# A change to a kernel

A Trainium2 kernel in raw Bass. Each change is traced through the code before it is run; then its result is given, and at the end why.

## The inputs

From the reference program:

~~~python
kernel_name = 'mk_adj_preln_d2_adj_r2_ce2e62'
_drawn_inputs = setup_inputs
def setup_inputs(seed: int=0):
    np.random.seed(seed)
    _w = jnp.asarray
    def _rec_inputs():
        import jax
        import jax.numpy as jnp
        _gk = jax.random.key(seed)
        x = -0.0005207 + 1.001 * jax.random.normal(jax.random.fold_in(_gk, 1), (4096, 128), jnp.float32)
        _w = (1.0 + jnp.arange(4096, dtype=jnp.float32)) ** (-0.5)
        _w = _w / _w.mean()
        _pij = jnp.clip(0.00195312 * _w[:, None] * _w[None, :], 0.0, 1.0)
        _a = jax.random.uniform(jax.random.fold_in(_gk, 2), (4096, 4096)) < _pij
        _a = jnp.logical_or(_a, jnp.eye(4096, dtype=bool))
        _af = _a.astype(jnp.float32)
        _af = _af * jax.random.uniform(jax.random.fold_in(_gk, 3), (4096, 4096), jnp.float32, 0.05, 1)
        adj = _af
        return (x, adj)
    x, adj = _rec_inputs()
    def _L0_gnn_setup():
        import jax, jax.numpy as jnp
        import numpy as np
        N = 8192
        IN_DIM = 128
        OUT_DIM = 128
        def _message(X, A, W):
            deg = jnp.sum(A, axis=1, keepdims=True)
            A_norm = A / jnp.where(deg > 0, deg, 1.0)
            return A_norm @ X @ W
        key = jax.random.key(seed)
        k1, k2, k3, k4 = jax.random.split(key, 4)
        X = jax.random.normal(k1, (N, IN_DIM), dtype=jnp.float32)
        A = jax.random.uniform(k2, (N, N), dtype=jnp.float32)
        W_in = jax.random.normal(k3, (IN_DIM, OUT_DIM), dtype=jnp.float32) / np.sqrt(IN_DIM)
        W_out = jax.random.normal(k4, (IN_DIM, OUT_DIM), dtype=jnp.float32) / np.sqrt(IN_DIM)
        return {'X': X, 'A': A, 'W_in': W_in, 'W_out': W_out}
    _L0_gnn_all = _L0_gnn_setup()
    _L0_gnn_in = {k: v for k, v in _L0_gnn_all.items() if k in ('W_in', 'W_out')}
    del _L0_gnn_all
    def _L1_gnn_setup():
        import jax, jax.numpy as jnp
        import numpy as np
        N = 8192
        U = 128
        AVG_DEGREE = 32
        key = jax.random.key(seed)
        kx, ka, kw = jax.random.split(key, 3)
        x = jax.random.normal(kx, (N, U), dtype=jnp.float32)
        adj = (jax.random.uniform(ka, (N, N)) < AVG_DEGREE / N).astype(jnp.float32)
        W = jax.random.normal(kw, (U, U), dtype=jnp.float32) * 0.05
        b = jnp.zeros((U,), dtype=jnp.float32)
        return {'x': x, 'adj': adj, 'W': W, 'b': b}
    _L1_gnn_all = _L1_gnn_setup()
    _L1_gnn_in = {k: v for k, v in _L1_gnn_all.items() if k in ('W', 'b')}
    del _L1_gnn_all
    return {'x': x, 'adj': adj, 'L0_gnn_W_in': _L0_gnn_in['W_in'], 'L0_gnn_W_out': _L0_gnn_in['W_out'], 'L1_gnn_W': _L1_gnn_in['W'], 'L1_gnn_b': _L1_gnn_in['b']}
def setup_inputs(seed=0):
    import zlib
    import numpy as np
    out = dict(_drawn_inputs(seed))
    spreads = {'L1_gnn_b': (0.0, 0.1)}
    factors = {}
    for name, (base, spread) in spreads.items():
        noise = np.random.default_rng([zlib.crc32(name.encode()), seed]).standard_normal(out[name].shape)
        drawn = base * np.exp(spread * noise) if base else spread * noise
        out[name] = jnp.asarray(drawn.astype(out[name].dtype))
    for name, factor in factors.items():
        out[name] = (out[name] * factor).astype(out[name].dtype)
    return out
~~~

## The kernel

This version passes the check below. Parts that the changes do not touch are left out, as marked.

~~~python
from contextlib import ExitStack
import concourse.bass as bass
from concourse import mybir
F32, F32R = mybir.dt.float32, mybir.dt.float32r
ACT = mybir.ActivationFunctionType
ALU = mybir.AluOpType
AX = mybir.AxisListType
N = 4096
D = 128
P = 128
NQ, R = 4, 32
SPAN = 1024
HALF = 512
ITERS = N // SPAN
NCX = SPAN // P
C = N // P
STRIPS = HALF // R
QCOLS = SPAN // NQ
PIECES = 2 * C // NCX
UPP = 4
UNITS = PIECES * UPP
PASS_UNITS = ITERS * UNITS
SLOTS = 4
TDEPTH = 4
SLOT_OF = (0, 2, 3, 1)
LEAD = 2
DVE_NORMS = (0, 4)
WHOLE = UNITS // 2
LOAD = 16 * NQ
EPS = 1e-5
def blocks_after(u):
    return (u - 1,) * (u > 0) + (u,) * (u == UNITS - 1)
def gnn_kernel(nc, x, adj, w_in, w_out, w_sage, bias, out):
    ctx = ExitStack()
    with ctx:
        def sb(name, shape, dt=F32):
            return ctx.enter_context(nc.sbuf_tensor(name, shape, dt))
        def bank(name):
            return ctx.enter_context(nc.psum_tensor(name, [P, HALF], F32))
        def sem(name):
            return ctx.enter_context(nc.semaphore(name))
        raw = sb("raw", [P, SLOTS, STRIPS * QCOLS])
        turned = sb("turned", [P, TDEPTH, 2, HALF])
        high = sb("high", [P, 4, HALF], F32R)
        low = sb("low", [P, 4, HALF], F32R)
        h_full = sb("h_full", [P, C, D])
        h_high = sb("h_high", [P, C, D], F32R)
        h_low = sb("h_low", [P, C, D], F32R)
        y_full = sb("y_full", [P, C // 2, D])
        y_high = sb("y_high", [P, C // 2, D], F32R)
        y_low = sb("y_low", [P, C // 2, D], F32R)
        x2 = sb("x2", [P, C, D])
# ... lines 53 to 78 left out
        half_sum = [bank("half_sum0"), bank("half_sum1")]
# ... lines 80 to 90 left out
        slot_in = [sem(f"slot_in{i}") for i in range(SLOTS)]
        unit_turned = sem("unit_turned")
# ... lines 93 to 95 left out
        unit_used = sem("unit_used")
        natural_used = sem("natural_used")
# ... lines 98 to 101 left out
        project_read = sem("project_read")
# ... lines 103 to 108 left out
        x_added = sem("x_added")
        x_scaled = sem("x_scaled")
# ... lines 111 to 113 left out
        y_ready = sem("y_ready")
        swish_ready = sem("swish_ready")
        sum_ready = sem("sum_ready")
        stored = sem("stored")
        block = ctx.enter_context(nc.Block())
        def turned_slot(unit):
            return unit % TDEPTH
        def natural_block(b):
            return raw[:, 2 * (b // 4 % 2) + 1, SPAN * (b % 4):SPAN * (b % 4 + 1)]
        def split_free(ps, unit):
            return unit - 1 if ps == 0 else unit - 3
        def splits(ps, v, u):
            before = ps * PASS_UNITS + v * UNITS + u
            return before if ps == 0 or (ps == 1 and isinstance(v, int) and v == 0 and u < WHOLE) else before - WHOLE
        def splits_of_kind(ps, v, u):
            before = ps * (PASS_UNITS // 2) + v * (UNITS // 2) + u // 2
            return before if ps == 0 else before - WHOLE // 2
        def whole_unit(ps, v, u):
            return ps == 1 and isinstance(v, int) and v == 0 and u < WHOLE
        def wait_unless_none(eng, sem_, value):
            if not isinstance(value, int) or value > 0:
                eng.wait_ge(sem_, value)
        def load_x_spans(eng, at, spans):
            for k in spans:
                for q in range(NQ):
                    r0 = SPAN * k + QCOLS * q
                    eng.dma_start(x_rows[at][R * q:R * (q + 1), NCX * k:NCX * (k + 1), :],
                                  x[r0:r0 + QCOLS, :].rearrange("(c r) d -> r c d", r=R)).then_inc(x_in[k], 16)
        @block.sync
        def _(sp):
            def load_turned(e, v, slot):
                h, k = divmod(e, C // NCX)
                for q in range(NQ):
                    src = adj[bass.ds(v * SPAN + h * HALF, HALF), SPAN * k + QCOLS * q:SPAN * k + QCOLS * (q + 1)]
                    sp.dma_start(raw[R * q:R * (q + 1), slot, :].rearrange("p (g x) -> p g x", g=STRIPS),
                                 src.rearrange("(g s) x -> s g x", s=R)).then_inc(slot_in[slot], 16)
            def load_natural(i, v):
                e, part = divmod(i, 2)
                k, hh = divmod(e, 2)
                dst = raw[:, 2 * (e % 2) + 1, 2 * SPAN * part:2 * SPAN * (part + 1)]
                for q in (1, 2, 3, 0):
                    r0 = SPAN * k + QCOLS * q + P * hh + 2 * R * part
                    src = adj[r0:r0 + 2 * R, bass.ds(v * SPAN, SPAN)]
                    sp.dma_start(dst[R * q:R * (q + 1), :].rearrange("p (j x) -> p j x", j=2),
                                 src.rearrange("(j r) x -> r j x", r=R)).then_inc(natural_in[i % SLOTS], 16)
            def load_x(at, spans):
                load_x_spans(sp, at, spans)
            def pass0(v, first=None):
                for e in range(PIECES):
                    n = v * PIECES + e
                    if not isinstance(n, int) or n >= 2:
                        sp.wait_ge(unit_turned, (n - 1) * UPP)
                    load_turned(e, v, 2 * (e % 2))
                    for i in (2 * e, 2 * e + 1):
                        if first is not None and e == 0:
                            load_x(0, (2 + i,))
                        wait_unless_none(sp, natural_used, v * C + 2 * i - 6)
                        load_natural(i, v)
                    if first is not None and e == 0:
                        first()
            def store(v, g):
                sp.wait_ge(sum_ready, v * 2 + g + 1)
                for q in range(NQ):
                    sp.dma_start(out[bass.ds(v * SPAN + QCOLS * q + P * g, P), :].rearrange("(j r) d -> r j d", r=R),
                                 x2[R * q:R * (q + 1), bass.ds(v * NCX + 4 * g, 4), :]).then_inc(stored, 16)
            def later_pass(ps, v, stores):
                for e in range(PIECES):
                    if ps == 1 and isinstance(v, int) and v == 0 and e < SLOTS:
                        if e == 0:
                            sp.wait_ge(unit_turned, PASS_UNITS - UPP)
                        elif e == 1:
                            sp.wait_ge(natural_used, ITERS * C - 4)
                            load_x(1, range(C // NCX))
                            sp.wait_ge(unit_turned, PASS_UNITS)
                        elif e == 2:
                            sp.wait_ge(natural_used, ITERS * C)
                        else:
                            sp.wait_ge(x_added, C)
                    else:
                        sp.wait_ge(unit_turned, ps * PASS_UNITS + v * UNITS + (e - 3) * UPP)
                    load_turned(e, v, SLOT_OF[e % SLOTS])
                    if stores and e == 6:
                        store(v - 1, 0)
                        store(v - 1, 1)
            def load_weights():
                for dst, src in ((w_in_sb, w_in), (w_out_sb, w_out), (w_sage_sb, w_sage)):
                    sp.dma_start(dst[:, :], src).then_inc(w_loaded, 16)
                for j in range(4):
                    sp.dma_start(bias_row[:, j, :], bias.rearrange("(a d) -> a d", a=1)).then_inc(w_loaded, 16)
            load_x(0, (0, 1))
            pass0(0, load_weights)
# ... lines 205 to 211 left out
            store(ITERS - 1, 1)
            sp.wait_ge(stored, 2 * ITERS * LOAD)
        @block.vector
        def _(dve):
            steps = [0]
            def step(ins):
                steps[0] += 1
                ins.then_inc(dve_step, 1)
            def settle():
                dve.wait_ge(dve_step, steps[0])
            def turn(ps, v, u):
                unit = ps * PASS_UNITS + v * UNITS + u
                e, w = divmod(u, UPP)
                if ps == 0:
                    slot, loads = 2 * (e % 2), v * (PIECES // 2) + e // 2 + 1
                else:
                    slot = SLOT_OF[e % SLOTS]
                    loads = (ITERS * PIECES // 2 * (slot % 2 == 0)
                             + ((ps - 1) * ITERS + v) * (PIECES // SLOTS) + e // SLOTS + 1)
                if w == 0:
                    dve.wait_ge(slot_in[slot], loads * LOAD)
                wait_unless_none(dve, unit_used, unit - TDEPTH + 1)
                src = raw[:, slot, :].rearrange("p (g x) -> p g x", g=STRIPS)[:, :, 64 * w:64 * (w + 1)]
                dst = turned[:, turned_slot(u), :, :].rearrange("p c (g s) -> p g c s", s=R)
                nc.vector.transpose(dst, src).then_inc(unit_turned, 1)
            def split_low(ps, v, u):
                unit = ps * PASS_UNITS + v * UNITS + u
                dve.wait_ge(high_ready, splits(ps, v, u) + 1)
                wait_unless_none(dve, unit_used, split_free(ps, unit))
                t = turned[:, turned_slot(u), :, :]
                if ps == 0:
                    nc.vector.tensor_tensor(low[:, 0:2, :], t, high[:, 0:2, :].bitcast(F32),
                                            ALU.subtract).then_inc(low_ready, 1)
                else:
                    nc.vector.tensor_tensor(low[:, u % 4, :], t[:, 1, :], high[:, u % 4, :].bitcast(F32),
                                            ALU.subtract).then_inc(low_ready, 1)
            def stage_half(v, h):
                dve.wait_ge(unit_used, v * UNITS + (h + 1) * (UNITS // 2))
                if h == 0:
                    wait_unless_none(dve, project_done, v * 4)
                nc.vector.tensor_copy(stage[:, 0, :, 2 * h:2 * h + 2, :].rearrange("p c q s -> p q c s"),
                                      half_sum[h][:, :].rearrange("p (q c s) -> p q c s", q=2, s=R)
                                      ).then_inc(half_staged, 1)
            def keep_project(v, g):
                dve.wait_ge(project_done, v * 4 + g + 1)
                dst = (x2 if g < 2 else p2)[:, :, :].rearrange("p c d -> p (c d)")
                nc.vector.tensor_copy(dst[:, bass.ds(v * SPAN + (g % 2) * HALF, HALF)],
                                      project[g % 2][:, :]).then_inc(project_read, 1)
            def split_natural(v, b):
                dve.wait_ge(row_summed, v * C + b + 1)
                nc.vector.tensor_tensor(nat_low[:, b % 2, :], natural_block(b), nat_high[:, b % 2, :].bitcast(F32),
                                        ALU.subtract).then_inc(nat_low_ready, 1)
            def turn_ahead(ps, v, u):
                turn(ps, *((v, u) if u < UNITS else (v + 1, u - UNITS)))
# ... lines 266 to 278 left out
                    if u in hooks:
                        hooks[u]()
            def moments(src, call):
                g, side = call % ITERS, call % 2
                for j in range(NCX):
                    step(nc.vector.bn_stats(stats[:, j, :], src[:, NCX * g + j, :]))
                settle()
                for j in range(NCX):
                    step(nc.vector.bn_aggr(mean_var[:, j, :], stats[:, j, :]))
                settle()
                if call >= 2:
                    dve.wait_ge(h_written, call - 1)
                nc.vector.tensor_scalar(var[:, side, :], mean_var[:, :, 1], EPS, None, ALU.add).then_inc(var_ready, 1)
            def norm_scale(src, call):
                g, side = call % ITERS, call % 2
                dve.wait_ge(std_ready, call + 1)
                step(nc.vector.reciprocal(inv_std[:, side, :], std[:, side, :]))
                settle()
                if call not in DVE_NORMS:
                    nc.vector.scalar_tensor_tensor(out=shift[:, side, :], in0=mean_var[:, :, 0], scalar=-1.0,
                                                   in1=inv_std[:, side, :], op0=ALU.mult, op1=ALU.mult
                                                   ).then_inc(scale_ready, 1)
                    return
                if call == ITERS:
                    dve.wait_ge(unit_used, PASS_UNITS)
                    dve.wait_ge(natural_used, ITERS * C)
                for j in range(NCX):
                    ins = nc.vector.tensor_scalar(h_full[:, NCX * g + j, :], src[:, NCX * g + j, :],
                                                  mean_var[:, j, 0:1], inv_std[:, side, j:j + 1],
                                                  ALU.subtract, ALU.mult)
                ins.then_inc(scale_ready, 1)
                dve.wait_ge(scale_ready, call + 1)
            def first_moments(g):
                dve.wait_ge(x_in[g], LOAD)
                moments(x_rows[0], g)
            def second_norm(g):
                blocks = range(NCX * g, NCX * (g + 1))
                if g == 0:
                    dve.wait_ge(x_in[g], 2 * LOAD)
                    for c in blocks:
                        nc.vector.scalar_tensor_tensor(out=x2[:, c, :], in0=x2[:, c, :], scalar=inv_deg[:, 0, c:c + 1],
                                                       in1=x_rows[1][:, c, :], op0=ALU.mult, op1=ALU.add
                                                       ).then_inc(x_added, 1)
                dve.wait_ge(x_added, NCX * (g + 1))
                dve.wait_ge(project_read, 4 * (g + 1))
                for c in blocks:
                    step(nc.vector.scalar_tensor_tensor(out=x2[:, c, :], in0=p2[:, c, :], scalar=inv_deg[:, 1, c:c + 1],
                                                        in1=x2[:, c, :], op0=ALU.mult, op1=ALU.add))
                settle()
                moments(x2, ITERS + g)
                norm_scale(x2, ITERS + g)
            def split_bias():
                dve.wait_ge(bias_high_ready, 1)
                nc.vector.tensor_tensor(bias_low[:, :], bias_row[:, 0, :], bias_parts[0:1, 0, :].bitcast(F32),
                                        ALU.subtract).then_inc(bias_low_ready, 1)
            nc.vector.memset(ones[:, :].bitcast(F32), 1.0).then_inc(ones_set, 1)
            first_moments(0)
            norm_scale(x_rows[0], 0)
# ... lines 337 to 341 left out
            def next_norm():
                norm_scale(x_rows[0], 2)
                first_moments(3)
            pass0(0, None, {0: next_norm, 2: lambda: norm_scale(x_rows[0], 3), 18: split_bias})
            with dve.Fori(1, ITERS) as v:
                pass0(v, v - 1)
            dve.wait_ge(row_summed, ITERS * C)
            dve.wait_ge(high_ready, PASS_UNITS)
            step(nc.vector.tensor_reduce(deg[:, 0, :], row_part[:, :].rearrange("p (v c) -> p c v", c=C),
# ... lines 351 to 361 left out
            settle()
            nc.vector.reciprocal(inv_deg[:, :, :], deg[:, :, :]).then_inc(deg_ready, 1)
            dve.wait_ge(deg_ready, 1)
            second_norm(0)
            turn(1, 0, 2)
            turn(1, 0, 3)
            second_norm(1)
            def keep_last(z):
                keep_project(ITERS - 1, 2 * z)
                keep_project(ITERS - 1, 2 * z + 1)
            def finish_y(v):
                for g in range(2):
                    dve.wait_ge(y_high_ready, v * 2 + g + 1)
                    nc.vector.tensor_tensor(y_low[:, bass.ds(v * 4 + 2 * g, 2), :],
                                            small[:, g, 0:2 * D].rearrange("p (c d) -> p c d", d=D),
                                            y_high[:, bass.ds(v * 4 + 2 * g, 2), :].bitcast(F32),
                                            ALU.subtract).then_inc(y_ready, 1)
            def finish_out(v):
                for g in range(2):
                    dve.wait_ge(swish_ready, v * 2 + g + 1)
                    place = x2[:, bass.ds(v * NCX + 4 * g, 4), :]
                    nc.vector.tensor_tensor(place, small[:, g, :].rearrange("p (c d) -> p c d", d=D), place,
                                            ALU.add).then_inc(sum_ready, 1)
            def later_pass(ps, v, finish, turned_before=LEAD, hooks={}, last=False):
                for u in range(UNITS):
                    if u % 2 == 0 and not whole_unit(ps, v, u):
                        split_low(ps, v, u)
                    if u + LEAD >= turned_before and not (last and u + LEAD >= UNITS):
                        turn_ahead(ps, v, u + LEAD)
                    if finish is not None and u == 10:
                        finish()
                    if u in hooks:
                        hooks[u]()
# ... lines 395 to 405 left out
        def _(pool):
            def low_parts(ps, v, hooks={}):
                for u in range(1, UNITS, 2):
                    if u in hooks:
                        hooks[u]()
                    if whole_unit(ps, v, u):
                        continue
                    unit = ps * PASS_UNITS + v * UNITS + u
                    pool.wait_ge(high_ready, splits(ps, v, u) + 1)
                    wait_unless_none(pool, unit_used, split_free(ps, unit))
                    if ps == 0:
                        nc.gpsimd.tensor_tensor(low[:, 2:4, :], turned[:, turned_slot(u), :, :],
                                                high[:, 2:4, :].bitcast(F32), ALU.subtract).then_inc(pool_low_ready, 1)
                        pool.wait_ge(row_summed, v * C + u + 1)
                        nc.gpsimd.tensor_tensor(nat_low[:, u % 2, :], natural_block(u),
                                                nat_high[:, u % 2, :].bitcast(F32),
                                                ALU.subtract).then_inc(pool_nat_low_ready, 1)
                    else:
                        nc.gpsimd.tensor_tensor(low[:, u % 4, :], turned[:, turned_slot(u), 1, :],
                                                high[:, u % 4, :].bitcast(F32), ALU.subtract).then_inc(pool_low_ready, 1)
            def low_h(call):
                pool.wait_ge(h_high_ready, call + 1)
                group = slice(NCX * (call % ITERS), NCX * (call % ITERS + 1))
                nc.gpsimd.tensor_tensor(h_low[:, group, :], h_full[:, group, :], h_high[:, group, :].bitcast(F32),
                                        ALU.subtract).then_inc(h_ready, 1)
            def add_x(g):
                pool.wait_ge(x_in[g], 2 * LOAD)
                if g == ITERS - 1:
                    pool.wait_ge(project_read, 4 * ITERS - 2)
                for c in range(NCX * g, NCX * (g + 1)):
                    nc.gpsimd.tensor_scalar(x2[:, c, :], x2[:, c, :], inv_deg[:, 0, c:c + 1], 0.0,
                                            ALU.mult, ALU.add).then_inc(x_scaled, 1)
                pool.wait_ge(x_scaled, NCX * g)
                group = slice(NCX * g, NCX * (g + 1))
                nc.gpsimd.tensor_tensor(x2[:, group, :], x2[:, group, :], x_rows[1][:, group, :],
                                        ALU.add).then_inc(x_added, NCX)
            low_h(0)
            low_parts(0, 0, {3: lambda: low_h(1), 5: lambda: low_h(2), 9: lambda: low_h(3)})
            with pool.Fori(1, ITERS) as v:
                low_parts(0, v)
            pool.wait_ge(deg_ready, 1)
            for g in range(1, ITERS):
                pool.wait_ge(x_added, NCX)
                add_x(g)
                if g >= 2:
                    low_h(ITERS + g - 2)
            low_h(2 * ITERS - 2)
            low_h(2 * ITERS - 1)
            for ps in (1, 2):
                low_parts(ps, 0)
                with pool.Fori(1, ITERS) as v:
                    low_parts(ps, v)
        @block.scalar
        def _(act):
            def split_high(ps, v, u):
                if whole_unit(ps, v, u):
                    return
                unit = ps * PASS_UNITS + v * UNITS + u
                act.wait_ge(unit_turned, unit + 1)
                wait_unless_none(act, unit_used, split_free(ps, unit))
                t = turned[:, turned_slot(u), :, :]
                if ps == 0:
                    h, c = divmod(2 * u, C)
                    for j in range(2):
                        ins = nc.scalar.activation(
                            high[:, 2 * (u % 2) + j, :], t[:, j, :], ACT.Copy,
                            accum_out=col_part[:, bass.ds(v * 2 * C + h * C + c + j, 1)])
                    ins.then_inc(high_ready, 1)
                else:
                    nc.scalar.activation(high[:, u % 4, :], t[:, 1, :], ACT.Copy).then_inc(high_ready, 1)
            def sum_rows(v, b):
                if b % 2 == 0:
                    act.wait_ge(natural_in[b // 2 % SLOTS], (v * (C // 2 // SLOTS) + b // 8 + 1) * LOAD)
                wait_unless_none(act, natural_used, v * C + b - 1)
                nc.scalar.activation(nat_high[:, b % 2, :], natural_block(b), ACT.Copy,
                                     accum_out=row_part[:, bass.ds(v * C + b, 1)]).then_inc(row_summed, 1)
            def stage_panel(v):
                act.wait_ge(natural_used, (v + 1) * C)
                for h in range(2):
                    nc.scalar.activation(stage[:, 1, :, 2 * h:2 * h + 2, :].rearrange("p c q s -> p q c s"),
                                         panel_sum[h][:, :].rearrange("p (q c s) -> p q c s", q=2, s=R),
                                         ACT.Copy).then_inc(panel_staged, 1)
            def take_root(call):
                act.wait_ge(var_ready, call + 1)
                nc.scalar.activation(std[:, call % 2, :], var[:, call % 2, :], ACT.Sqrt).then_inc(std_ready, 1)
            def write_h(call):
                g, side = call % ITERS, call % 2
                src = x_rows[0] if call < ITERS else x2
                act.wait_ge(scale_ready, call + 1)
                group = slice(NCX * g, NCX * (g + 1))
                if call in DVE_NORMS:
                    nc.scalar.activation(h_full[:, group, :], h_full[:, group, :], ACT.Relu).then_inc(h_written, 1)
                else:
                    for j in range(NCX):
                        c = NCX * g + j
                        ins = nc.scalar.activation(h_full[:, c, :], src[:, c, :], ACT.Relu,
                                                   bias=shift[:, side, j:j + 1], scale=inv_std[:, side, j:j + 1])
                    ins.then_inc(h_written, 1)
                act.wait_ge(h_written, call + 1)
                nc.scalar.activation(h_high[:, group, :], h_full[:, group, :], ACT.Copy).then_inc(h_high_ready, 1)
            def pass0(v, prev, hooks={}):
                for u in range(UNITS):
                    split_high(0, v, u)
                    if prev is not None and u == 1:
                        stage_panel(prev)
                    for b in blocks_after(u):
                        sum_rows(v, b)
                    if u in hooks:
                        hooks[u]()
            def split_bias():
                act.wait_ge(w_loaded, 7 * 16)
                nc.scalar.activation(bias_parts[0:1, :, :], bias_row[:, :, :], ACT.Copy).then_inc(bias_high_ready, 1)
                act.wait_ge(bias_low_ready, 1)
                for j in range(4):
                    act.dma_start(bias_parts[1:2, j, :].bitcast(F32), bias_low[:, :].bitcast(F32)).then_inc(bias_ready, 16)
            def next_h(call):
                write_h(call)
                take_root(call + 1)
# ... lines 524 to 529 left out
            write_h(ITERS)
            act.wait_ge(project_done, 4 * (ITERS - 1))
            act.wait_ge(unit_used, PASS_UNITS)
            nc.scalar.activation(stage[:, 0, :, 2:4, :].rearrange("p c q s -> p q c s"),
                                 half_sum[1][:, :].rearrange("p (q c s) -> p q c s", q=2, s=R),
                                 ACT.Copy).then_inc(half_staged, 1)
            stage_panel(ITERS - 1)
            for call in range(ITERS + 1, 2 * ITERS):
                take_root(call)
                write_h(call)
            def stage_half(ps, v, h):
                act.wait_ge(unit_used, (ps * ITERS + v) * UNITS + (h + 1) * (UNITS // 2))
                act.wait_ge(project_done, 4 * ITERS + ((ps - 1) * ITERS + v) * 2)
                nc.scalar.activation(late_stage[:, :, 2 * h:2 * h + 2, :].rearrange("p c q s -> p q c s"),
                                     half_sum[h][:, :].rearrange("p (q c s) -> p q c s", q=2, s=R),
                                     ACT.Copy).then_inc(half_staged, 1)
            def swish_y(v):
                for g in range(2):
                    act.wait_ge(project_done, 4 * ITERS + v * 2 + g + 1)
                    z = project[g][:, :].rearrange("p (b two d) -> p b two d", two=2, d=D)
                    nc.scalar.activation(y_full[:, bass.ds(v * 4 + 2 * g, 2), :], z[:, :, 0, :], ACT.Silu)
                    nc.scalar.activation(small[:, g, 0:2 * D].rearrange("p (c d) -> p c d", d=D), z[:, :, 1, :],
                                         ACT.Silu)
                    nc.scalar.activation(y_high[:, bass.ds(v * 4 + 2 * g, 2), :], z[:, :, 1, :],
                                         ACT.Silu).then_inc(y_high_ready, 1)
            def swish_out(v):
                for g in range(2):
                    act.wait_ge(project_done, 6 * ITERS + v * 2 + g + 1)
                    act.wait_ge(y_ready, 2 * ITERS)
                    nc.scalar.activation(small[:, g, :], project[g][:, :], ACT.Silu).then_inc(swish_ready, 1)
            def later_pass(ps, v, prev, swish):
                for u in range(UNITS):
                    split_high(ps, v, u)
                    if prev is not None and u == 3:
                        stage_half(prev[0], prev[1], 1)
                    if prev is not None and u == 8:
                        swish()
                    if u == 19:
                        stage_half(ps, v, 0)
# ... lines 569 to 577 left out
        def _(pe):
            def turned_unit(ps, v, u):
                unit = ps * PASS_UNITS + v * UNITS + u
                h, c = divmod(2 * u, C)
                if u % (UNITS // 2) == 0:
                    wait_unless_none(pe, half_staged, (ps * ITERS + v) * 2 + h - 1)
                acc = half_sum[h][:, :]
                if whole_unit(ps, v, u):
                    pe.wait_ge(unit_turned, unit + 1)
                    for j in range(2):
                        ins = nc.tensor.matmul(acc, h_full[:, c + j, :], turned[:, turned_slot(u), j, :],
                                               start=c + j == 0, stop=c + j == C - 1)
                    return ins
                pe.wait_ge(high_ready, splits(ps, v, u) + 1)
                if ps == 0:
                    parts = [(h_high[:, c + j, :], h_low[:, c + j, :], 2 * (u % 2) + j) for j in range(2)]
                elif ps == 1:
                    parts = [(h_high[:, c + 1, :], h_low[:, c + 1, :], u % 4)]
                    nc.tensor.matmul(acc, h_full[:, c, :], turned[:, turned_slot(u), 0, :], start=c == 0, stop=False)
                else:
                    parts = [(y_high[:, c // 2, :], y_low[:, c // 2, :], u % 4)]
                    nc.tensor.matmul(acc, y_full[:, c // 2, :], turned[:, turned_slot(u), 0, :],
                                     start=c == 0, stop=False)
                for hh, hl, s in parts:
                    nc.tensor.matmul(acc, hh, high[:, s, :], start=ps == 0 and c == 0 and s % 2 == 0, stop=False)
                    nc.tensor.matmul(acc, hl, high[:, s, :], start=False, stop=False)
                pe.wait_ge((low_ready, pool_low_ready)[u % 2], splits_of_kind(ps, v, u) + 1)
                for hh, hl, s in parts:
                    ins = nc.tensor.matmul(acc, hh, low[:, s, :], start=False,
                                           stop=c == C - 2 and s == parts[-1][2])
                return ins
            def natural(v, b):
                if b == 0:
                    wait_unless_none(pe, panel_staged, v * 2)
                halves = [(panel_sum[hh][:, :], slice(HALF * hh, HALF * (hh + 1))) for hh in range(2)]
                pe.wait_ge(row_summed, v * C + b + 1)
                for acc, half in halves:
                    nc.tensor.matmul(acc, h_high[:, b, :], nat_high[:, b % 2, half], start=b == 0, stop=False)
                for acc, half in halves:
                    nc.tensor.matmul(acc, h_low[:, b, :], nat_high[:, b % 2, half], start=False, stop=False)
                pe.wait_ge((nat_low_ready, pool_nat_low_ready)[b % 2], v * (C // 2) + b // 2 + 1)
                for acc, half in halves:
                    ins = nc.tensor.matmul(acc, h_high[:, b, :], nat_low[:, b % 2, half], start=False, stop=b == C - 1)
                ins.then_inc(natural_used, 1)
            def weights0(v, z):
                pe.wait_ge(half_staged, v * 2 + 2)
                pe.wait_ge(panel_staged, v * 2 + 2)
                for g in range(2):
                    if z == 1:
                        pe.wait_ge(project_read, v * 4 + g + 1)
                    for j in range(4):
                        ins = nc.tensor.matmul(project[g][:, D * j:D * (j + 1)],
                                               stage[:, z, 4 * g + j, :, :].rearrange("p q s -> p (q s)"),
                                               (w_in_sb if z == 0 else w_out_sb)[:, :], start=True, stop=True)
                    ins.then_inc(project_done, 1)
            def later_weights(ps, v):
                pe.wait_ge(half_staged, (ps * ITERS + v) * 2 + 2)
                for g in range(2):
                    pe.wait_ge(*((project_read, 4 * ITERS) if ps == 1 else (y_high_ready, 2 * ITERS)))
                    nc.tensor.matmul(project[g][:, :], ones[:, :], bias_parts[:, :, :].rearrange("p j d -> p (j d)"),
                                     start=True, stop=False)
                    for j in range(4):
                        ins = nc.tensor.matmul(project[g][:, D * j:D * (j + 1)],
                                               late_stage[:, 4 * g + j, :, :].rearrange("p q s -> p (q s)"),
                                               w_sage_sb[:, :], start=False, stop=j == 3)
                    ins.then_inc(project_done, 1)
            def pass0(v, prev):
                for u in range(UNITS):
                    if u < UNITS // 2 and isinstance(v, int) and u % 4 == 0:
                        pe.wait_ge(h_ready, u // 4 + 1)
                    ins = turned_unit(0, v, u)
                    ins.then_inc(unit_used, 1)
                    for b in blocks_after(u):
                        natural(v, b)
                    if prev is not None and u in (9, 13):
                        weights0(prev, (u - 9) // 4)
            pass0(0, None)
            pe.wait_ge(w_loaded, 7 * 16)
            pe.wait_ge(ones_set, 1)
            pe.wait_ge(bias_ready, 4 * 16)
            with pe.Fori(1, ITERS) as v:
                pass0(v, v - 1)
            def later_pass(ps, v, prev):
                for u in range(UNITS):
                    if whole_unit(ps, v, u) and u % 4 == 0:
                        pe.wait_ge(h_written, ITERS + u // 4 + 1)
                    if isinstance(v, int) and ps == 1 and v == 0 and u == WHOLE:
                        pe.wait_ge(h_ready, 2 * ITERS)
                    if isinstance(v, int) and ps == 2 and v == 0 and u < UNITS // 2 and u % 4 == 0:
                        pe.wait_ge(y_ready, 2 * (u // 4 + 1))
                    ins = turned_unit(ps, v, u)
                    ins.then_inc(unit_used, 1)
                    if prev is not None and u == 4:
                        later_weights(*prev)
                    if isinstance(v, int) and ps == 1 and v == 0 and u in (1, 3):
                        weights0(ITERS - 1, u // 2)
# ... lines 674 to 680 left out
_INS = ["x", "adj", "L0_gnn_W_in", "L0_gnn_W_out", "L1_gnn_W", "L1_gnn_b"]
def kernel(**inputs):
# ... lines 683 to 688 left out
    for name in _INS:
        a = _np.ascontiguousarray(inputs[name])
        arrays[f"in_{name}_dram"] = a
        args.append(nc.dram_tensor(f"in_{name}_dram", a.shape, _mybir.dt.from_np(a.dtype), kind="ExternalInput").ap())
    args.append(nc.dram_tensor("out_0_dram", (4096, 128), _mybir.dt.float32, kind="ExternalOutput").ap())
# ... lines 694 to 697 left out
~~~

## The check

Each version is built for the chip and then run in the instruction-level simulator with its race detector on. The run must end, and the outputs must be finite and agree with the reference within bounds. A version can fail by a data race, a semaphore race, a deadlock, NaN or inf, wrong values, a read of memory that it has not written, or a refusal by the build. The simulator fills memory that was never written with NaN and refuses most reads of bytes that still belong to an earlier tile.

## Change 1, to the kernel above

~~~diff
--- before.py
+++ after.py
@@ -22,12 +22,19 @@
 PASS_UNITS = ITERS * UNITS
 SLOTS = 4
 TDEPTH = 4
-SLOT_OF = (0, 2, 3, 1)
+ORDER = ((0, 1, 2, 3), (2, 3, 1, 0), (0, 1, 2, 3))
+SLOT_OF = ((0, 2, 0, 2), (0, 2, 3, 1), (1, 3, 0, 2))
 LEAD = 2
 DVE_NORMS = (0, 4)
 WHOLE = UNITS // 2
 LOAD = 16 * NQ
 EPS = 1e-5
+def rows_of(ps, v):
+    return v if ps == 1 else v * -1 + (ITERS - 1)
+def half_of(ps, p):
+    return 1 - p if ps == 1 else p
+def block_at(ps, c):
+    return NCX * ORDER[ps][c // NCX] + c % NCX
 def blocks_after(u):
     return (u - 1,) * (u > 0) + (u,) * (u == UNITS - 1)
 def gnn_kernel(nc, x, adj, w_in, w_out, w_sage, bias, out):
@@ -118,6 +125,8 @@
         block = ctx.enter_context(nc.Block())
         def turned_slot(unit):
             return unit % TDEPTH
+        def span_of(call):
+            return ORDER[call // ITERS][call % ITERS]
         def natural_block(b):
             return raw[:, 2 * (b // 4 % 2) + 1, SPAN * (b % 4):SPAN * (b % 4 + 1)]
         def split_free(ps, unit):
@@ -141,10 +150,10 @@
                                   x[r0:r0 + QCOLS, :].rearrange("(c r) d -> r c d", r=R)).then_inc(x_in[k], 16)
         @block.sync
         def _(sp):
-            def load_turned(e, v, slot):
-                h, k = divmod(e, C // NCX)
+            def load_turned(ps, e, v):
+                h, k, slot = half_of(ps, e // SLOTS), ORDER[ps][e % SLOTS], SLOT_OF[ps][e % SLOTS]
                 for q in range(NQ):
-                    src = adj[bass.ds(v * SPAN + h * HALF, HALF), SPAN * k + QCOLS * q:SPAN * k + QCOLS * (q + 1)]
+                    src = adj[bass.ds(rows_of(ps, v) * SPAN + h * HALF, HALF), SPAN * k + QCOLS * q:SPAN * k + QCOLS * (q + 1)]
                     sp.dma_start(raw[R * q:R * (q + 1), slot, :].rearrange("p (g x) -> p g x", g=STRIPS),
                                  src.rearrange("(g s) x -> s g x", s=R)).then_inc(slot_in[slot], 16)
             def load_natural(i, v):
@@ -153,7 +162,7 @@
                 dst = raw[:, 2 * (e % 2) + 1, 2 * SPAN * part:2 * SPAN * (part + 1)]
                 for q in (1, 2, 3, 0):
                     r0 = SPAN * k + QCOLS * q + P * hh + 2 * R * part
-                    src = adj[r0:r0 + 2 * R, bass.ds(v * SPAN, SPAN)]
+                    src = adj[r0:r0 + 2 * R, bass.ds(rows_of(0, v) * SPAN, SPAN)]
                     sp.dma_start(dst[R * q:R * (q + 1), :].rearrange("p (j x) -> p j x", j=2),
                                  src.rearrange("(j r) x -> r j x", r=R)).then_inc(natural_in[i % SLOTS], 16)
             def load_x(at, spans):
@@ -163,7 +172,7 @@
                     n = v * PIECES + e
                     if not isinstance(n, int) or n >= 2:
                         sp.wait_ge(unit_turned, (n - 1) * UPP)
-                    load_turned(e, v, 2 * (e % 2))
+                    load_turned(0, e, v)
                     for i in (2 * e, 2 * e + 1):
                         if first is not None and e == 0:
                             load_x(0, (2 + i,))
@@ -173,25 +182,24 @@
                         first()
             def store(v, g):
                 sp.wait_ge(sum_ready, v * 2 + g + 1)
+                k = rows_of(2, v)
                 for q in range(NQ):
-                    sp.dma_start(out[bass.ds(v * SPAN + QCOLS * q + P * g, P), :].rearrange("(j r) d -> r j d", r=R),
-                                 x2[R * q:R * (q + 1), bass.ds(v * NCX + 4 * g, 4), :]).then_inc(stored, 16)
+                    sp.dma_start(out[bass.ds(k * SPAN + QCOLS * q + P * g, P), :].rearrange("(j r) d -> r j d", r=R),
+                                 x2[R * q:R * (q + 1), bass.ds(k * NCX + 4 * g, 4), :]).then_inc(stored, 16)
             def later_pass(ps, v, stores):
                 for e in range(PIECES):
-                    if ps == 1 and isinstance(v, int) and v == 0 and e < SLOTS:
-                        if e == 0:
-                            sp.wait_ge(unit_turned, PASS_UNITS - UPP)
-                        elif e == 1:
-                            sp.wait_ge(natural_used, ITERS * C - 4)
-                            load_x(1, range(C // NCX))
-                            sp.wait_ge(unit_turned, PASS_UNITS)
-                        elif e == 2:
-                            sp.wait_ge(natural_used, ITERS * C)
-                        else:
-                            sp.wait_ge(x_added, C)
+                    first = isinstance(v, int) and e < SLOTS
+                    if first and (ps == 2 or e < 2):
+                        continue
+                    if first and e == 2:
+                        sp.wait_ge(natural_used, ITERS * C - 4)
+                        load_x(1, ORDER[1])
+                        sp.wait_ge(natural_used, ITERS * C)
+                    elif first:
+                        sp.wait_ge(x_added, C)
                     else:
                         sp.wait_ge(unit_turned, ps * PASS_UNITS + v * UNITS + (e - 3) * UPP)
-                    load_turned(e, v, SLOT_OF[e % SLOTS])
+                    load_turned(ps, e, v)
                     if stores and e == 6:
                         store(v - 1, 0)
                         store(v - 1, 1)
@@ -222,12 +230,12 @@
             def turn(ps, v, u):
                 unit = ps * PASS_UNITS + v * UNITS + u
                 e, w = divmod(u, UPP)
+                slot = SLOT_OF[ps][e % SLOTS]
                 if ps == 0:
-                    slot, loads = 2 * (e % 2), v * (PIECES // 2) + e // 2 + 1
+                    loads = v * (PIECES // 2) + e // 2 + 1
                 else:
-                    slot = SLOT_OF[e % SLOTS]
-                    loads = (ITERS * PIECES // 2 * (slot % 2 == 0)
-                             + ((ps - 1) * ITERS + v) * (PIECES // SLOTS) + e // SLOTS + 1)
+                    loads = ((ITERS * PIECES // 2 - 1) * (slot % 2 == 0)
+                             + ((ps - 1) * ITERS + v) * (PIECES // SLOTS) + e // SLOTS + 1 - (ps == 2))
                 if w == 0:
                     dve.wait_ge(slot_in[slot], loads * LOAD)
                 wait_unless_none(dve, unit_used, unit - TDEPTH + 1)
@@ -255,7 +263,7 @@
             def keep_project(v, g):
                 dve.wait_ge(project_done, v * 4 + g + 1)
                 dst = (x2 if g < 2 else p2)[:, :, :].rearrange("p c d -> p (c d)")
-                nc.vector.tensor_copy(dst[:, bass.ds(v * SPAN + (g % 2) * HALF, HALF)],
+                nc.vector.tensor_copy(dst[:, bass.ds(rows_of(0, v) * SPAN + (g % 2) * HALF, HALF)],
                                       project[g % 2][:, :]).then_inc(project_read, 1)
             def split_natural(v, b):
                 dve.wait_ge(row_summed, v * C + b + 1)
@@ -279,7 +287,7 @@
                     if u in hooks:
                         hooks[u]()
             def moments(src, call):
-                g, side = call % ITERS, call % 2
+                g, side = span_of(call), call % 2
                 for j in range(NCX):
                     step(nc.vector.bn_stats(stats[:, j, :], src[:, NCX * g + j, :]))
                 settle()
@@ -290,7 +298,7 @@
                     dve.wait_ge(h_written, call - 1)
                 nc.vector.tensor_scalar(var[:, side, :], mean_var[:, :, 1], EPS, None, ALU.add).then_inc(var_ready, 1)
             def norm_scale(src, call):
-                g, side = call % ITERS, call % 2
+                g, side = span_of(call), call % 2
                 dve.wait_ge(std_ready, call + 1)
                 step(nc.vector.reciprocal(inv_std[:, side, :], std[:, side, :]))
                 settle()
@@ -311,22 +319,24 @@
             def first_moments(g):
                 dve.wait_ge(x_in[g], LOAD)
                 moments(x_rows[0], g)
-            def second_norm(g):
+            def second_norm(i):
+                g = span_of(ITERS + i)
                 blocks = range(NCX * g, NCX * (g + 1))
-                if g == 0:
+                if i == 0:
                     dve.wait_ge(x_in[g], 2 * LOAD)
                     for c in blocks:
                         nc.vector.scalar_tensor_tensor(out=x2[:, c, :], in0=x2[:, c, :], scalar=inv_deg[:, 0, c:c + 1],
                                                        in1=x_rows[1][:, c, :], op0=ALU.mult, op1=ALU.add
                                                        ).then_inc(x_added, 1)
-                dve.wait_ge(x_added, NCX * (g + 1))
-                dve.wait_ge(project_read, 4 * (g + 1))
+                dve.wait_ge(x_added, NCX * (i + 1))
+                if g == rows_of(0, ITERS - 1):
+                    dve.wait_ge(project_read, 4 * ITERS)
                 for c in blocks:
                     step(nc.vector.scalar_tensor_tensor(out=x2[:, c, :], in0=p2[:, c, :], scalar=inv_deg[:, 1, c:c + 1],
                                                         in1=x2[:, c, :], op0=ALU.mult, op1=ALU.add))
                 settle()
-                moments(x2, ITERS + g)
-                norm_scale(x2, ITERS + g)
+                moments(x2, ITERS + i)
+                norm_scale(x2, ITERS + i)
             def split_bias():
                 dve.wait_ge(bias_high_ready, 1)
                 nc.vector.tensor_tensor(bias_low[:, :], bias_row[:, 0, :], bias_parts[0:1, 0, :].bitcast(F32),
@@ -379,7 +389,7 @@
             def finish_out(v):
                 for g in range(2):
                     dve.wait_ge(swish_ready, v * 2 + g + 1)
-                    place = x2[:, bass.ds(v * NCX + 4 * g, 4), :]
+                    place = x2[:, bass.ds(rows_of(2, v) * NCX + 4 * g, 4), :]
                     nc.vector.tensor_tensor(place, small[:, g, :].rearrange("p (c d) -> p c d", d=D), place,
                                             ALU.add).then_inc(sum_ready, 1)
             def later_pass(ps, v, finish, turned_before=LEAD, hooks={}, last=False):
@@ -425,17 +435,18 @@
                                                 high[:, u % 4, :].bitcast(F32), ALU.subtract).then_inc(pool_low_ready, 1)
             def low_h(call):
                 pool.wait_ge(h_high_ready, call + 1)
-                group = slice(NCX * (call % ITERS), NCX * (call % ITERS + 1))
+                group = slice(NCX * span_of(call), NCX * (span_of(call) + 1))
                 nc.gpsimd.tensor_tensor(h_low[:, group, :], h_full[:, group, :], h_high[:, group, :].bitcast(F32),
                                         ALU.subtract).then_inc(h_ready, 1)
-            def add_x(g):
+            def add_x(i):
+                g = span_of(ITERS + i)
                 pool.wait_ge(x_in[g], 2 * LOAD)
-                if g == ITERS - 1:
+                if g == rows_of(0, ITERS - 1):
                     pool.wait_ge(project_read, 4 * ITERS - 2)
                 for c in range(NCX * g, NCX * (g + 1)):
                     nc.gpsimd.tensor_scalar(x2[:, c, :], x2[:, c, :], inv_deg[:, 0, c:c + 1], 0.0,
                                             ALU.mult, ALU.add).then_inc(x_scaled, 1)
-                pool.wait_ge(x_scaled, NCX * g)
+                pool.wait_ge(x_scaled, NCX * i)
                 group = slice(NCX * g, NCX * (g + 1))
                 nc.gpsimd.tensor_tensor(x2[:, group, :], x2[:, group, :], x_rows[1][:, group, :],
                                         ALU.add).then_inc(x_added, NCX)
@@ -444,11 +455,11 @@
             with pool.Fori(1, ITERS) as v:
                 low_parts(0, v)
             pool.wait_ge(deg_ready, 1)
-            for g in range(1, ITERS):
-                pool.wait_ge(x_added, NCX)
-                add_x(g)
-                if g >= 2:
-                    low_h(ITERS + g - 2)
+            pool.wait_ge(x_added, NCX)
+            for i in range(1, ITERS):
+                add_x(i)
+                if i >= 2:
+                    low_h(ITERS + i - 2)
             low_h(2 * ITERS - 2)
             low_h(2 * ITERS - 1)
             for ps in (1, 2):
@@ -489,7 +500,7 @@
                 act.wait_ge(var_ready, call + 1)
                 nc.scalar.activation(std[:, call % 2, :], var[:, call % 2, :], ACT.Sqrt).then_inc(std_ready, 1)
             def write_h(call):
-                g, side = call % ITERS, call % 2
+                g, side = span_of(call), call % 2
                 src = x_rows[0] if call < ITERS else x2
                 act.wait_ge(scale_ready, call + 1)
                 group = slice(NCX * g, NCX * (g + 1))
@@ -537,11 +548,12 @@
             for call in range(ITERS + 1, 2 * ITERS):
                 take_root(call)
                 write_h(call)
-            def stage_half(ps, v, h):
-                act.wait_ge(unit_used, (ps * ITERS + v) * UNITS + (h + 1) * (UNITS // 2))
+            def stage_half(ps, v, p):
+                h = half_of(ps, p)
+                act.wait_ge(unit_used, (ps * ITERS + v) * UNITS + (p + 1) * (UNITS // 2))
                 act.wait_ge(project_done, 4 * ITERS + ((ps - 1) * ITERS + v) * 2)
                 nc.scalar.activation(late_stage[:, :, 2 * h:2 * h + 2, :].rearrange("p c q s -> p q c s"),
-                                     half_sum[h][:, :].rearrange("p (q c s) -> p q c s", q=2, s=R),
+                                     half_sum[p][:, :].rearrange("p (q c s) -> p q c s", q=2, s=R),
                                      ACT.Copy).then_inc(half_staged, 1)
             def swish_y(v):
                 for g in range(2):
@@ -582,21 +594,24 @@
                 if u % (UNITS // 2) == 0:
                     wait_unless_none(pe, half_staged, (ps * ITERS + v) * 2 + h - 1)
                 acc = half_sum[h][:, :]
+                blocks = [block_at(ps, c), block_at(ps, c + 1)]
                 if whole_unit(ps, v, u):
                     pe.wait_ge(unit_turned, unit + 1)
                     for j in range(2):
-                        ins = nc.tensor.matmul(acc, h_full[:, c + j, :], turned[:, turned_slot(u), j, :],
+                        ins = nc.tensor.matmul(acc, h_full[:, blocks[j], :], turned[:, turned_slot(u), j, :],
                                                start=c + j == 0, stop=c + j == C - 1)
                     return ins
                 pe.wait_ge(high_ready, splits(ps, v, u) + 1)
                 if ps == 0:
-                    parts = [(h_high[:, c + j, :], h_low[:, c + j, :], 2 * (u % 2) + j) for j in range(2)]
+                    parts = [(h_high[:, blocks[j], :], h_low[:, blocks[j], :], 2 * (u % 2) + j) for j in range(2)]
                 elif ps == 1:
-                    parts = [(h_high[:, c + 1, :], h_low[:, c + 1, :], u % 4)]
-                    nc.tensor.matmul(acc, h_full[:, c, :], turned[:, turned_slot(u), 0, :], start=c == 0, stop=False)
+                    parts = [(h_high[:, blocks[1], :], h_low[:, blocks[1], :], u % 4)]
+                    nc.tensor.matmul(acc, h_full[:, blocks[0], :], turned[:, turned_slot(u), 0, :],
+                                     start=c == 0, stop=False)
                 else:
-                    parts = [(y_high[:, c // 2, :], y_low[:, c // 2, :], u % 4)]
-                    nc.tensor.matmul(acc, y_full[:, c // 2, :], turned[:, turned_slot(u), 0, :],
+                    place = blocks[0] // 2
+                    parts = [(y_high[:, place, :], y_low[:, place, :], u % 4)]
+                    nc.tensor.matmul(acc, y_full[:, place, :], turned[:, turned_slot(u), 0, :],
                                      start=c == 0, stop=False)
                 for hh, hl, s in parts:
                     nc.tensor.matmul(acc, hh, high[:, s, :], start=ps == 0 and c == 0 and s % 2 == 0, stop=False)
~~~

### Trace

1. The diff, hunk by hunk.
- Constants: `ORDER` and a per-pass `SLOT_OF`; helpers `rows_of`, `half_of`, `block_at`, `span_of`.
- SP `load_turned`, `load_natural`: rows, half, span and raw slot come from the helpers.
- SP `store`: x2 and out spans are remapped.
- SP `later_pass`: pass 1 skips pieces 0 and 1 of v=0; pass 2 skips 0 to 3; the x load moves to e=2; two `unit_turned` waits go.
- DVE `turn`: new slot and `loads` for `slot_in`.
- DVE `keep_project`, `finish_out`: remapped x2/p2 spans. `moments`, `norm_scale`, `second_norm`: remapped spans; the `project_read` wait becomes conditional.
- Pool `low_h`, `add_x`: remapped spans; the `x_added` wait leaves the loop.
- ACT `write_h`: span. ACT `stage_half`: half_sum[p] goes to half h of late_stage.
- PE `turned_unit`: h and y block indices go through `block_at`.
No allocation changes.

2. Constants: UNITS=32, PIECES=8, PASS_UNITS=128, LOAD=64, NCX=8, C=32. In pass 0, e=0..7 gives h=e//4, k=e%4 and slots 0,2,0,2,..., equal to the old `divmod(e, 4)` and `2 * (e % 2)`. Rows run 3,2,1,0 for v=0..3. For a Fori v of 1..3, `v * -1 + 3` ends in 2..0, inside adj. With v-1 it is 3..1. No out-of-range address follows.

3. Is the data for the skipped pass 1 pieces really in raw? Pass 0 at v=3 reads rows 0; e=6 and 7 put h=1, k=2 and 3 in slots 0 and 2. Pass 1 at v=0 uses rows 0, `half_of(1, 0)`=1, k=2 and 3, slots 0 and 2. These are the same tiles. Later natural loads go to slots 1 and 3 only (`2 * (e % 2) + 1`), and the printed x load comes at e=2. The bytes survive.

4. Is the same true for pass 2? Pass 1 at v=3 reads rows 3; e=4..7 have half 0, k=2,3,1,0 in slots 0,2,3,1. Pass 2 at v=0 uses rows 3, half 0, k=0,1,2,3 in slots 1,3,0,2. Each k matches its slot. The first overwrite is e=4 into slot 1, after `unit_turned` reaches 256+4, when piece 0 has been turned. Closed.

5. `slot_in` counts. Slot 0 gets 4 loads per v in pass 0, 16 in all. Pass 1: e=0 waits 15+0+0+1=16, already there. e=4 waits 17, the first new load. v=1, e=0 waits 15+2+0+1=18, which is load 18. v=3, e=4 waits 23, and 16+7 loads were issued. Slot 3 at e=2 waits 1, at e=6 waits 2; pass 1 ends at 8. Pass 2: e=0 in slot 1 waits 8+0+1-1=8; e=4 waits 9; e=2 in slot 0 waits 15+8+1-1=23. v=1, e=0 in slot 1 waits 10: 8 plus e=4 of v=0 (9) plus its own (10). No wait can be met by a partial load of another piece, since each slot's next load waits for the earlier piece to be turned.

6. Reuse after that: piece e waits (e-3)*4 turned units, which is the end of piece e-4, the previous owner of the slot in each pass. At v=1, e=0 the threshold reaches back to piece 5 of the row before, exclusive: piece 4 has been turned. This holds.

7. The removed `unit_turned` waits guarded loads into slots 0 and 2 that no longer exist. Slot 3 still waits `natural_used` 128. The x load still waits 124, at which point blocks up to 27 are consumed; 28..31 lie in slot 3 (28//4%2=1). The definition of `x_rows` is left out, but slot 1 is written only after `x_added` 32, so the earlier protection is intact whether or not it lies there.

8. Does the dropped `project_read` wait leave x2 or p2 unordered? `keep_project` now puts v=0,1,2,3 into spans 3,2,1,0. `second_norm` and `add_x` take spans 2,3,1,0. Span 0, the late one, waits 16 on DVE and 14 on Pool (both `rows_of(0, 3)`=0). For spans 2, 3 and 1 the writes are from v<=2, issued before the DVE's deg reciprocal if they sit in pass 0 as its `pass0(v, v - 1)` implies. The Trainium skill warns that the DRAIN after every DVE op does not make a same-engine read after write safe; a wait or an explicit drain is needed. There is one: `dve.wait_ge(deg_ready, 1)` before `second_norm(0)`, on a DVE instruction after those copies in the strict-FIFO queue. Pool also waits `deg_ready`. The kernel uses that last-instruction form elsewhere, for example one `h_written` for eight activations.

9. `x_added`: DVE posts 8 for span 2, Pool passes 8 once, then posts 16, 24, 32 in order. A repeated wait for 8 added nothing. `second_norm(i)` waits 8(i+1), matching span `ORDER[1][i]`. `x_scaled` is cumulative, 8i, correct by call position. `x_in[2]`, `[3]`, `[1]`, `[0]` each reach 128 from `load_x(1, ORDER[1])`.

10. The second h: call 4 writes span 2, call 5 span 3, 6 span 1, 7 span 0 in DVE, ACT and Pool alike through `span_of`. PE at u=0 waits `h_written` 5 and reads block 16, in span 2; u=4 waits 6 and reads block 24; u=12 waits 8 and reads block 0. Overwriting the old h follows `unit_used` 128 and `natural_used` 128 on DVE at call 4, before `scale_ready`.

11. Numbers: a unit holds blocks 8k+2w and 8k+2w+1. `block_at(1, c)` gives exactly that, for instance u=9: c=18, span 1, block 10. `start` still follows position c==0. In pass 2 `block_at` is the identity, so `y_full` and `y_high` places keep c//2.

12. Half order: in pass 1 half_sum[0] holds h=1. ACT waits 16 units for p=0 and copies it to q columns 2:4; p=1 fills 0:2. Both precede PE's `half_staged` wait, and PE's reuse counts are by position. Pass 0 staging keeps identity and its `half_of` is identity too.

13. Output: in pass 2 span 3-v is added in x2 and stored to span 3-v; `store(ITERS - 1, 1)` is span 0. Degree sums over v are unordered sums, so reversal changes nothing but rounding.

14. Could a cycle appear? SP at e=3 needs `x_added` 32, hence `project_read` 14, hence PE's `weights0` at u=1 and the DVE's kept copies. DVE first needs slot 1 at unit 12. The hook table is left out, but this chain has the same positions as in the passing code and its early part waits for fewer loads.

15. The riskiest new access is the read in `second_norm(0)` of x2 and p2 without `project_read`; `dve.wait_ge(deg_ready, 1)` closes it. The reused raw tiles match by rows, half, span and slot. Partly left out: kernel, pass0. The forecast is a pass, with some doubt left for the hidden lines and the negative register factor.

Verdict before the run: it passes the check (chance of passing: 87 in 100).

### Result

The version deadlocked.

~~~text
DeadlockException: Deadlock detected!
simulate(): machine quiescent with 22 timeline(s) still parked — deadlock:
  Core 0: DVE waits for SP, SP waits for PE, PE waits for DVE.
  The program has branches, so an instruction said to be still to come may never run.
  Core 0: DVE is stuck at I-7709 (FusedRegOps, just before kernel.py:244): slot_in0 (Sem115) is 1024 a
~~~

## Trying a fix

The DVE is parked in `turn` on `slot_in0`, which holds 1024, or 16 loads; the message is cut before the wanted count. `turn_ahead` crosses a row end with the same `ps`. In the last pass 0 iteration it calls `turn(0, 4, 0)`, asking 4*4+0+1=17 loads. Load 17 was pass 1's piece 0, which the changed SP skips by `ps == 2 or e < 2`. PE then lacks low parts and SP likely lacks `natural_used`. The same slip follows pass 1: `turn(1, 4, 0)` wants load 24 in slot 0, although pass 2 keeps piece 0 in slot 1. A repair must give units 0 and 1 their own pass's slot and count. Turning them at each row's start does so without reloading the tiles, and needs no register-dependent choice of slot.

~~~diff
--- before.py
+++ after.py
@@ -271,5 +271,6 @@
                                         ALU.subtract).then_inc(nat_low_ready, 1)
             def turn_ahead(ps, v, u):
-                turn(ps, *((v, u) if u < UNITS else (v + 1, u - UNITS)))
+                if u < UNITS:
+                    turn(ps, v, u)
             def pass0(v, prev, hooks={}):
                 for u in range(UNITS):
@@ -355,5 +356,9 @@
             pass0(0, None, {0: next_norm, 2: lambda: norm_scale(x_rows[0], 3), 18: split_bias})
             with dve.Fori(1, ITERS) as v:
+                for u in range(LEAD):
+                    turn(0, v, u)
                 pass0(v, v - 1)
+            for u in range(LEAD):
+                turn(1, 0, u)
             dve.wait_ge(row_summed, ITERS * C)
             dve.wait_ge(high_ready, PASS_UNITS)
@@ -394,4 +399,7 @@
                                             ALU.add).then_inc(sum_ready, 1)
             def later_pass(ps, v, finish, turned_before=LEAD, hooks={}, last=False):
+                if not whole_unit(ps, v, 0):
+                    for u in range(LEAD):
+                        turn(ps, v, u)
                 for u in range(UNITS):
                     if u % 2 == 0 and not whole_unit(ps, v, u):
~~~

Pass 1 now asks slot 0 for 16 loads and pass 2 asks slot 1 for 8, both already issued. Each unit is still turned once and in order; in the later passes the two turns only move over a row boundary. The risk lies in the left-out lines: DVE `pass0` likely calls `turn_ahead`, and pass 1's first row likely skips its first four units. A second fault hidden in the remapped spans is possible but was not found. Chance of passing: 85 in 100.

The patched version passed the check.

The run confirms that no wait is left stuck and that the outputs agree; the patched version was not run on a chip. The patch cures both lookaheads and keeps the skipped loads and the reused tiles. The try guessed that the left-out DVE `pass0` calls `turn_ahead`. The pass bears this out, since otherwise the added turns would turn units 0 and 1 of those rows twice. The patch gives up the lookahead over a row's end: units 0 and 1 are now turned only at the start of their own row, or straight after the pass 0 loop for pass 1. The `later_pass` hunk was not tested alone.

## Why change 1 failed

A wait for at least a count passes only if the count already reached, together with the increments that can still come while the waiting engine stands still, makes up that count. Before the change both formulas gave pass 1's piece 0 the same slot and count, 4 * 4 + 1 = 17 and `ITERS * PIECES // 2` + 1 = 17, and pass 2's likewise, 16 + 8 + 1 = 25. A lookahead that kept the old `ps` was therefore harmless. The second fault adds a rule: the slot must be the one that holds the unit's tile, and the count must cover that tile's load and be reachable. Otherwise the engine waits in vain or reads the wrong bytes. A chip would hang too; no chip run is shown.

The trace in hindsight. Step 5 is false where it says "e=0 waits 15+0+0+1=16, already there". It assumed that unit 0 of pass 1 is turned through the `ps == 1` formula with its `- 1`. The printed `turn_ahead` passes `ps` through, and `turn(1, 0, 2)` after `second_norm(0)` shows that units 0 and 1 were turned earlier, in pass 0's lines that are left out. The patched version makes the step's sum true by turning them with `turn(1, 0, u)`.

Step 14 weighed a cycle but only from piece 3 on; its remark that the early part waits for fewer loads is false for the failing version, since the lookahead still waits for 17 and the ring closes before piece 3.

Step 5 errs again at the end of pass 1, and step 4, whose table of tiles and slots is right, calls the point closed without asking which slot the lookahead reads. Slot 0 gets only 16 + 7 = 23 loads before pass 2, and its load 24 is pass 2's piece 6, which SP issues only after `unit_turned` reaches 268. That second fault never showed in a run of its own; the patched version mends it together with the first.

To carry over. When loads are skipped or slot orders made per pass, evaluate every lookahead call that crosses a pass boundary with the arguments it actually passes, and compare its slot with the place of the tile, and its semaphore target with the increments already made and those that can still come without the waiting engine.
